# A change to a kernel

A Trainium2 kernel in Tile for eight cores. Each change is traced through the code before it is run; then its result is given, and at the end why.

## The inputs

From the reference program:

~~~python
kernel_name = 'mk_flamingo_gated_d1_seqx_r4_356c52'
~~~

The reference program's inputs, by name, type and shape, before any split over the cores:

~~~text
x: bfloat16 [32, 128, 512]
ctx_2048: bfloat16 [32, 128, 512]
g_xattn: bfloat16 [1]
g_ffn: bfloat16 [1]
L0_xattn_q_w: bfloat16 [512, 512]
L0_xattn_q_b: bfloat16 [512]
L0_xattn_k_w: bfloat16 [512, 512]
L0_xattn_k_b: bfloat16 [512]
L0_xattn_v_w: bfloat16 [512, 512]
L0_xattn_v_b: bfloat16 [512]
L0_xattn_k_img_w: bfloat16 [512, 512]
L0_xattn_k_img_b: bfloat16 [512]
L0_xattn_v_img_w: bfloat16 [512, 512]
L0_xattn_v_img_b: bfloat16 [512]
L0_xattn_o_w: bfloat16 [512, 512]
L0_xattn_o_b: bfloat16 [512]
L0_xattn_norm_q_w: bfloat16 [512]
L0_xattn_norm_k_w: bfloat16 [512]
L0_xattn_norm_k_img_w: bfloat16 [512]
L0_ffn_W_fc: bfloat16 [2048, 512]
L0_ffn_W_proj: bfloat16 [512, 2048]
~~~

## The kernel

This version passes the check below.

~~~python
from contextlib import ExitStack
import numpy as np
import concourse.tile as tile
from concourse import mybir
from concourse.libnrt import PhysicalAddress, get_dma_mask_from_physical, logical_to_physical_core_id
from concourse.masks import make_identity
F32 = mybir.dt.float32
BF16 = mybir.dt.bfloat16
ALU = mybir.AluOpType
ACTF = mybir.ActivationFunctionType
AX = mybir.AxisListType
ALL = ("core_a", "core_b", "hbm")
P = 128
NB = 4
D = 512
HID = 2048
ET_ = mybir.EngineType
SCALE = 1.0 / float(np.sqrt(32.0))
def input_shard_spec():
    return {
        "x": (ALL, None, None),
        "ctx_2048": (ALL, None, None),
        "L0_ffn_W_fc": (ALL, None),
        "L0_ffn_W_proj": (None, ALL),
    }
ORDER = """
xst0 sg1 xrs0 vps:hp xst1 xn0 ab1 tg1 as1 vec xrs1 xtp0:tp xn1:G xT0:A km0:s qm0:s sgs1 tg km1:hp ksq0 mask1
xtp1:hp qsq0 kn0:D xT1:D ktp0:u qn0:A sg2 kT0 qtp0:tp xst2 qm1:hp xst3 qT0:A S0 ksq1 xrs2 kn1:A qsq1 val1:G
M02 M03 M00 km2:u ksq2 vm2:s M01 vc2 xrs3 mtp0:tp kn2:A tpw1:hp neg0 qn1:D ST0 E00 qtp1:hp ktp1:tp E03 xn2:G
E02 mine1:D vm0:u ktp2:hp obt kT1 qT1:D E01 vc0 kT2 xtp2:tp xn3:G S1 M11 M10 L0:u xT2:A rLa0 res0 M13 M12
qm2:hp res3 U0:u rLb0 qsq2 aT0 vm1:hp mtp1:tp qn2:A xtp3:u neg1 xT3:A res1 qtp2:hp vc1 ST1 qT2:D E13 E12 send1
E11 as2 op0:hp E10 qm3:u x10 S2 qsq3 st0 M21 L1:tp km3:hp sgs2 vm3:s M23 M22 rLa1 qn3:A rs0 ksq3 rLb1 M20
qtp3:hp yn0:G vc3 mtp2:tp U1:u neg2 kn3:A ytp0:tp ST2 aT1 ktp3:hp yT0:A kT3 qT3:D op1:u E21 x11 E23 F03:hp E20
E22 ab2 R03 res2 st1 S3 M32 L2:u F01:hp F02:s rs1 yn1:G H03 rLa2 U2:u rLb2 M31 R02 R01 ytp1:tp F00:hp M30 M33
yT1:A mtp3:hp aT2 H02 op2:u neg3 R00 ST3 mask2 val2:D E33 E32 x12 E30 F13:hp H01 E31 F10:s R13 tpw2:tp st2
L3:u F11:s rs2 U3:hp rLa3 F12:hp G02:G mine2:D yn2:D rLb3 H00 G03:G H13 aT3 ytp2:hp G00:D R10 R11 yT2:A op3:u
G01:D F23:s G13:G fs0:hp x13 F22:s R12 H10 F20:s st3 G10:D send2 R23 rs3 yn3 fb0 ytp3:tp F21:s yT3:D H12 R20
sp0:hp R22 H20 R21 H11 F33:u F31:s R33 H22 G11:D H23 H21 G12:D F32:u G23:D ra0 F30:hp H33 R31 H31 G21:D r20
y00:hp G22:G R32 G20:G fs2:tp G31:D R30 y01:s fs1:hp H32 G33:D H30 o00 G30:G G32:D y11:hp fb2 fb1 fs3:tp o01
e01 sp1:u y10:s ra1 y21:hp fb3 sp2:tp sp3:u r21 o11 ra2 y20:s o10 e11 ra3 r22 o21 y31:hp e21 o20 e20 r23 o31
y30:s o30 e31 e30
"""
def kernel(tc, ins, outs):
    nc = tc.nc
    out = outs[0]
    x, ctx = ins["x"], ins["ctx_2048"]
    with (
        tc.sbuf_pool(name="const", bufs=1) as cp,
        tc.sbuf_pool(name="work", bufs=2) as wp,
        tc.psum_pool(name="ps", bufs=1) as pp,
        tc.manual_schedule(engines={ET_.PE, ET_.DVE, ET_.Activation, ET_.Pool}),
    ):
        def psum(tag, shape, name, dt=F32):
            return pp.tile(shape, dt, name=name, tag=tag, bufs={"tp": 1, "u": 1, "hp": 2, "s": 4}[tag])
        ctx2 = ctx.rearrange("b t d -> (b t) d")
        xv = x.rearrange("b t d -> t b d")
        ctxT = [cp.tile([P, 4, 256], BF16, name=f"ctxT{h}") for h in range(2)]
        wT = {nm: cp.tile([P, 4, 512], BF16, name="wT_" + nm) for nm in ("k_img_w", "v_img_w", "q_w", "o_w")}
        x_sb = [cp.tile([P, 2, D], BF16, name=f"x_sb{h}") for h in range(2)]
        wf = cp.tile([P, 2, 8, 64], BF16, name="wf")
        wpj = cp.tile([P, 4, 4, 64], BF16, name="wpj")
        wname = {"k": "k_img_w", "q": "q_w", "v": "v_img_w", "o": "o_w"}
        def load_wT(k):
            nc.sync.dma_start_transpose(out=wT[wname[k]][:], in_=ins["L0_xattn_" + wname[k]][:, :])
        vb_bc = cp.tile([P, D], BF16, name="vb_bc")
        ob_bc = cp.tile([P, D], BF16, name="ob_bc")
        kb_row = cp.tile([1, D], BF16, name="kb_row")
        qb_row = cp.tile([1, D], BF16, name="qb_row")
        nc.sync.dma_start_transpose(out=ctxT[0][:], in_=ctx2[0:256, :])
        nc.scalar.dma_start(out=wf[:], in_=ins["L0_ffn_W_fc"].rearrange("(j p) (g e) -> p j g e", p=P, e=64))
        nc.scalar.preload_act_table_set("natural_log_exp_and_others")
        nc.scalar.dma_start(out=x_sb[0][:], in_=xv[:, 0:2, :])
        load_wT("k")
        load_wT("q")
        nc.sync.dma_start(out=wpj[:], in_=ins["L0_ffn_W_proj"].rearrange("(c p) (g e) -> p c g e", p=P, e=64))
        load_wT("v")
        nc.sync.dma_start(out=vb_bc[:], in_=ins["L0_xattn_v_img_b"][None, :].to_broadcast((P, D)))
        nc.sync.dma_start(out=x_sb[1][:], in_=xv[:, 2:4, :])
        nc.sync.dma_start_transpose(out=ctxT[1][:], in_=ctx2[256:512, :])
        load_wT("o")
        nc.sync.dma_start(out=ob_bc[:], in_=ins["L0_xattn_o_b"][None, :].to_broadcast((P, D)))
        vrow = cp.tile([8, P], BF16, name="vrow")
        nc.gpsimd.dma_start(out=kb_row[:], in_=ins["L0_xattn_k_img_b"][None, :])
        for k, nm in ((1, "norm_k_img_w"), (0, "norm_q_w")):
            nc.gpsimd.dma_start(out=vrow[4 * k : 4 * k + 4, :], in_=ins["L0_xattn_" + nm].rearrange("(c p) -> c p", p=P))
        nc.gpsimd.dma_start(out=qb_row[:], in_=ins["L0_xattn_q_b"][None, :])
        ident = cp.tile([P, P], BF16, name="ident")
        make_identity(nc, ident[:])
        g_sb = cp.tile([P, 2], BF16, name="g_sb")
        nc.gpsimd.dma_start(out=g_sb[:, 0:1], in_=ins["g_xattn"][None, :].to_broadcast((P, 1)))
        nc.gpsimd.dma_start(out=g_sb[:, 1:2], in_=ins["g_ffn"][None, :].to_broadcast((P, 1)))
        ones = cp.tile([P, P], BF16, name="ones")
        nc.vector.memset(ones[:], 1.0)
        inv32 = cp.tile([P, 1], F32, name="inv32")
        nc.vector.memset(inv32[:], 1.0 / 32.0)
        eps_ln = cp.tile([P, 1], F32, name="eps_ln")
        nc.vector.memset(eps_ln[:], 1e-5)
        eps_rms = cp.tile([P, 1], F32, name="eps_rms")
        nc.vector.memset(eps_rms[:], 1e-6)
        eps_ffn = cp.tile([P, 1], F32, name="eps_ffn")
        nc.vector.memset(eps_ffn[:], float(np.finfo(np.float32).eps))
        Ms = []
        for b in range(NB):
            m = cp.tile([P, 4, P], BF16, name=f"M{b}")
            nc.vector.memset(m[:], 0.0)
            Ms.append(m)
        wps = psum("s", [P, 4, P], "warm")
        for k in range(12):
            nc.tensor.matmul(wps[:], lhsT=Ms[0][:, 0, :], rhs=Ms[0][:], start=True, stop=True)
        vecs = cp.tile([P, 8], F32, name="vecs")
        wqk = cp.tile([P, 4], F32, name="wqk")
        tg = cp.tile([P, 2], F32, name="tg")
        obias = cp.tile([P, D], F32, name="obias")
        x1 = [cp.tile([P, D], F32, name=f"x1_{b}") for b in range(NB)]
        xnT = [cp.tile([P, 4, P], BF16, name=f"xnT{b}") for b in range(NB)]
        kT = [cp.tile([P, 4, P], BF16, name=f"kT{b}") for b in range(NB)]
        qT = [cp.tile([P, 4, P], BF16, name=f"qT{b}") for b in range(NB)]
        V = [cp.tile([P, D], BF16, name=f"V{b}") for b in range(NB)]
        xn2T = [cp.tile([P, 4, P], BF16, name=f"xn2T{b}") for b in range(NB)]
        o_sb = [cp.tile([P, D], BF16, name=f"o_sb{b}") for b in range(NB)]
        mine1 = cp.tile([P, 2, 4, P], BF16, name="mine1")
        mine2 = cp.tile([P, 2, 4, P], BF16, name="mine2")
        every1 = cp.tile([P, 8, 1024], BF16, name="every1")
        every2 = cp.tile([P, 8, 1024], BF16, name="every2")
        W1 = every1[:].rearrange("p r (j c h) -> p r j c h", j=2, c=4)
        W2 = every2[:].rearrange("p r (j d) -> p r j d", j=2)
        def rstd_of(dst, src, eps, scale=1.0):
            nc.scalar.activation(out=dst, in_=src, func=ACTF.Ln, bias=eps, scale=scale)
            nc.scalar.activation(out=dst, in_=dst, func=ACTF.Exp, scale=-0.5)
        def small(name, w=1):
            return wp.tile([P, w], F32, name=name, tag=name, bufs=4)
        def copy(e, dst, src):
            if e == "A":
                nc.scalar.activation(out=dst, in_=src, func=ACTF.Copy)
            else:
                nc.vector.tensor_copy(out=dst, in_=src)
        ENG = {None: nc.vector, "D": nc.vector, "G": nc.gpsimd}
        xs = [x_sb[b // 2][:, b % 2, :] for b in range(NB)]
        T = {}
        ops = {}
        def op(f):
            ops[f.__name__] = f
            return f
        def transposed(src, t, name):
            tp = psum(t, [P, 4, P], name, BF16)
            for dk in range(4):
                nc.tensor.transpose(tp[:, dk, :], src[:, dk * P : (dk + 1) * P], ident[:])
            return tp
        def layernorm_stats(src, k):
            st = small("st", 6)
            nc.vector.bn_stats(out=st[:], in_=src)
            T[k] = small("mv", 2)
            nc.vector.bn_aggr(out=T[k][:], in_=st[:])
        def layernorm_rstd(k, kr):
            T[kr] = small("rs")
            rstd_of(T[kr][:], T[k][:, 1:2], eps_ln[:])
        def layernorm_apply(e, src, k, kr, kn):
            T[kn] = wp.tile([P, D], BF16, name="xn", tag="xn", bufs=3)
            ENG[e].tensor_scalar(out=T[kn][:], in0=src, scalar1=T[k][:, 0:1], scalar2=T[kr][:], op0=ALU.subtract, op1=ALU.mult)
        @op
        def vps(b, q, e, t):
            T["vps"] = psum(t, [P, 8], "vps", BF16)
            nc.tensor.transpose(T["vps"][:], vrow[:], ident[:8, :8])
        @op
        def vec(b, q, e, t):
            nc.vector.tensor_copy(out=vecs[:], in_=T["vps"][:])
            nc.vector.scalar_tensor_tensor(out=wqk[:], in0=vecs[:, 0:4], scalar=SCALE, in1=vecs[:, 4:8], op0=ALU.mult, op1=ALU.mult)
        @op
        def tga(b, q, e, t):
            nc.scalar.activation(out=tg[:], in_=g_sb[:], func=ACTF.Exp, scale=2.0)
        @op
        def tgd(b, q, e, t):
            nc.vector.tensor_scalar(out=tg[:], in0=tg[:], scalar1=1.0, scalar2=None, op0=ALU.add)
            nc.vector.reciprocal(out=tg[:], in_=tg[:])
            nc.vector.tensor_scalar(out=tg[:], in0=tg[:], scalar1=-2.0, scalar2=1.0, op0=ALU.mult, op1=ALU.add)
        @op
        def obt(b, q, e, t):
            nc.vector.tensor_scalar(out=obias[:], in0=ob_bc[:], scalar1=tg[:, 0:1], scalar2=None, op0=ALU.mult)
        @op
        def res(b, q, e, t):
            nc.gpsimd.tensor_tensor(out=x1[b][:], in0=xs[b], in1=obias[:], op=ALU.add)
        wsh = {1: wf, 2: wpj}
        mine = {1: mine1, 2: mine2}
        def bc(t):
            return t[:].unsqueeze(2).to_broadcast((P, 16, 64))
        def w3(k):
            return wsh[k][:].rearrange("p a g e -> p (a g) e")
        def w_act(k, nm, func):
            T[nm, k] = wp.tile([P, 16, 64], BF16, name=nm, tag=nm, bufs=2)
            nc.scalar.activation(out=T[nm, k][:], in_=w3(k), func=func)
        @op
        def ab(k, q, e, t):
            w_act(k, "ab", ACTF.Abs)
        @op
        def sg(k, q, e, t):
            w_act(k, "sg", ACTF.Sign)
        @op
        def wscale(k, q, e, t):
            asum = small("asum", 16)
            nc.vector.tensor_reduce(out=asum[:], in_=w3(k), axis=AX.X, op=ALU.add, apply_absolute_value=True)
            T["sc", k] = wp.tile([P, 16], BF16, name="sc", tag="sc", bufs=2)
            nc.vector.tensor_scalar(out=T["sc", k][:], in0=asum[:], scalar1=1.0 / 64.0, scalar2=1e-8, op0=ALU.mult, op1=ALU.max)
            T["th", k] = small("th", 16)
            nc.vector.tensor_scalar(out=T["th", k][:], in0=T["sc", k][:], scalar1=0.501953125, scalar2=None, op0=ALU.mult)
        @op
        def mask(k, q, e, t):
            nc.vector.tensor_tensor(out=T["ab", k][:], in0=T["ab", k][:], in1=bc(T["th", k]), op=ALU.is_gt)
        @op
        def sgs(k, q, e, t):
            nc.gpsimd.tensor_tensor(out=T["sg", k][:], in0=T["sg", k][:], in1=bc(T["sc", k]), op=ALU.mult)
        @op
        def val(k, q, e, t):
            ENG[e].tensor_tensor(out=T["ab", k][:], in0=T["ab", k][:], in1=T["sg", k][:], op=ALU.mult)
        @op
        def tpw(k, q, e, t):
            qv = T["ab", k][:].rearrange("p (j g) e -> p j (g e)", j=4 if k == 2 else 2)
            T["tpw", k] = psum(t, [P, 2, 4, P], "tpw", BF16)
            for j in range(2):
                for c in range(4):
                    src = qv[:, c, j * P : (j + 1) * P] if k == 2 else qv[:, j, c * P : (c + 1) * P]
                    nc.tensor.transpose(T["tpw", k][:, j, c, :], src, ident[:])
        @op
        def minew(k, q, e, t):
            copy(e, mine[k][:], T["tpw", k][:])
        @op
        def send(k, q, e, t):
            if k == 1:
                T["cc"] = outer.enter_context(tc.collective(replica_groups=[list(range(8))], shared_outs=[every1[:], every2[:]], sems=2))
            cc, every = T["cc"], every1 if k == 1 else every2
            cc.remote_dma_broadcast_einops(every[:], mine[k][:].rearrange("p j c h -> p (j c h)"), remote_sem=cc.sems[k - 1], repeat="R p f -> S p R f")
            cc.wait_inc(cc.sems[k - 1], 16, acquire=[every[:]])
            if k == 2:
                outer.close()
                T["cc"] = outer.enter_context(tc.collective(replica_groups=[list(range(8))], shared_outs=[t[:] for t in rcv.values()], sems=len(pieces)))
                T["sem"] = dict(zip(pieces, T["cc"].sems))
        @op
        def xst(b, q, e, t):
            layernorm_stats(xs[b], ("xmv", b))
        @op
        def xrs(b, q, e, t):
            layernorm_rstd(("xmv", b), ("xrs", b))
        @op
        def xn(b, q, e, t):
            layernorm_apply(e, xs[b], ("xmv", b), ("xrs", b), ("xn", b))
        @op
        def xtp(b, q, e, t):
            T["xtp", b] = transposed(T["xn", b], t, "xtp")
        @op
        def xT(b, q, e, t):
            copy(e, xnT[b][:], T["xtp", b][:])
        def proj(w, src, bias_row, t, name):
            ps = psum(t, [P, 512], name)
            nc.tensor.matmul(ps[:], lhsT=ones[0:1, :], rhs=bias_row[:], start=True, stop=False)
            for dk in range(4):
                nc.tensor.matmul(ps[:], lhsT=src[:, dk, :], rhs=w[:, dk, :], start=False, stop=dk == 3)
            return ps
        def ctx_of(b):
            return ctxT[b // 2][:, :, (b % 2) * P : (b % 2 + 1) * P]
        @op
        def km(b, q, e, t):
            T["km", b] = proj(wT["k_img_w"], ctx_of(b), kb_row, t, "km")
        @op
        def qm(b, q, e, t):
            T["qm", b] = proj(wT["q_w"], xnT[b], qb_row, t, "qm")
        def rms(k, kr):
            sq = wp.tile([P, D], BF16, name="sq", tag="sq", bufs=2)
            T[kr] = small("ssq")
            nc.scalar.activation(out=sq[:], in_=T[k][:], func=ACTF.Square, accum_out=T[kr][:])
            rstd_of(T[kr][:], T[kr][:], eps_rms[:], scale=1.0 / D)
        def rms_apply(e, k, kr, kn):
            T[kn] = wp.tile([P, D], BF16, name="kqn", tag="kqn", bufs=4)
            if e == "A":
                nc.scalar.activation(out=T[kn][:], in_=T[k][:], func=ACTF.Copy, scale=T[kr][:])
            else:
                nc.vector.tensor_scalar(out=T[kn][:], in0=T[k][:], scalar1=T[kr][:], scalar2=None, op0=ALU.mult)
        @op
        def ksq(b, q, e, t):
            rms(("km", b), ("kr", b))
        @op
        def qsq(b, q, e, t):
            rms(("qm", b), ("qr", b))
        @op
        def kn(b, q, e, t):
            rms_apply(e, ("km", b), ("kr", b), ("kn", b))
        @op
        def qn(b, q, e, t):
            rms_apply(e, ("qm", b), ("qr", b), ("qn", b))
        @op
        def ktp(b, q, e, t):
            T["ktp", b] = transposed(T["kn", b], t, "ktp")
        @op
        def qtp(b, q, e, t):
            T["qtp", b] = transposed(T["qn", b], t, "qtp")
        @op
        def kTo(b, q, e, t):
            nc.vector.tensor_tensor(out=kT[b][:], in0=T["ktp", b][:], in1=wqk[:].unsqueeze(2).to_broadcast((P, 4, P)), op=ALU.mult)
        @op
        def qTo(b, q, e, t):
            copy(e, qT[b][:], T["qtp", b][:])
        @op
        def vm(b, q, e, t):
            T["vm", b] = psum(t, [P, 512], "vm")
            for dk in range(4):
                nc.tensor.matmul(T["vm", b][:], lhsT=ctx_of(b)[:, dk, :], rhs=wT["v_img_w"][:, dk, :], start=dk == 0, stop=dk == 3)
        @op
        def vc(b, q, e, t):
            nc.vector.tensor_tensor(out=V[b][:], in0=T["vm", b][:], in1=vb_bc[:], op=ALU.add)
        @op
        def S(b, q, e, t):
            T["S", b] = [psum("s", [P, 4, P], "S") for _ in range(4)]
            for ob in range(4):
                for i in range(4):
                    r = slice(32 * i, 32 * i + 32)
                    nc.tensor.matmul(T["S", b][i][:, ob, :], lhsT=qT[b][r, ob, :], rhs=kT[b][r, ob, :], start=True, stop=True, tile_position=(32 * i, 0))
        @op
        def M(b, i, e, t):
            nc.vector.tensor_reduce(out=Ms[b][:, :, 32 * i : 32 * i + 1], in_=T["S", b][i][:], axis=AX.X, op=ALU.max, negate=True)
        @op
        def mtp(b, q, e, t):
            T["mtp", b] = psum(t, [P, 4, P], "mtp", BF16)
            for ob in range(4):
                nc.tensor.transpose(T["mtp", b][:, ob, :], Ms[b][:, ob, :], ident[:])
        @op
        def neg(b, q, e, t):
            T["neg", b] = wp.tile([P, 4, P], BF16, name="negm", tag="negm", bufs=2)
            nc.vector.tensor_copy(out=T["neg", b][:], in_=T["mtp", b][:])
        @op
        def ST(b, q, e, t):
            T["E", b] = wp.tile([P, 4, 4, P], BF16, name="E", tag="E", bufs=2)
            T["ST", b] = sts = [psum("s", [P, 4, P], "ST") for _ in range(4)]
            for i in range(4):
                nc.tensor.matmul(sts[i][:], lhsT=ones[32 * i : 32 * i + 1, :], rhs=T["neg", b][32 * i : 32 * i + 1, :, :], start=True, stop=False, tile_position=(32 * i, 0), skip_group_check=True)
            for ob in range(4):
                for i in range(4):
                    r = slice(32 * i, 32 * i + 32)
                    nc.tensor.matmul(sts[i][:, ob, :], lhsT=kT[b][r, ob, :], rhs=qT[b][r, ob, :], start=False, stop=True, tile_position=(32 * i, 0), skip_group_check=True)
        @op
        def E(b, i, e, t):
            nc.scalar.activation(out=T["E", b][:, i], in_=T["ST", b][i][:], func=ACTF.Exp)
        @op
        def L(b, q, e, t):
            T["L", b] = psum(t, [P, 4, P], "L")
            for i in range(4):
                nc.tensor.matmul(T["L", b][32 * i : 32 * i + 32, :, :], lhsT=ones[:, 0:32], rhs=T["E", b][:, i], start=True, stop=True, tile_position=(0, 32 * i))
        @op
        def U(b, q, e, t):
            T["U", b] = psum(t, [P, 4, P], "U")
            for ob in range(4):
                for i in range(4):
                    hd = ob * 4 + i
                    nc.tensor.matmul(T["U", b][32 * i : 32 * i + 32, ob, :], lhsT=V[b][:, 32 * hd : 32 * hd + 32], rhs=T["E", b][:, i, ob, :], start=True, stop=True, tile_position=(0, 32 * i))
        @op
        def rLa(b, q, e, t):
            T["rL", b] = wp.tile([P, 4, P], F32, name="rL", tag="rL", bufs=2)
            nc.scalar.activation(out=T["rL", b][:], in_=T["L", b][:], func=ACTF.Ln)
        @op
        def rLb(b, q, e, t):
            nc.scalar.activation(out=T["rL", b][:], in_=T["rL", b][:], func=ACTF.Exp, scale=-1.0)
        @op
        def aT(b, q, e, t):
            T["aT", b] = wp.tile([P, 4, P], BF16, name="aT", tag="aT", bufs=2)
            nc.vector.tensor_tensor(out=T["aT", b][:], in0=T["U", b][:], in1=T["rL", b][:], op=ALU.mult)
        @op
        def opj(b, q, e, t):
            T["op", b] = psum(t, [P, 512], "op")
            for ob in range(4):
                nc.tensor.matmul(T["op", b][:], lhsT=T["aT", b][:, ob, :], rhs=wT["o_w"][:, ob, :], start=ob == 0, stop=ob == 3)
        @op
        def x1o(b, q, e, t):
            nc.vector.scalar_tensor_tensor(out=x1[b][:], in0=T["op", b][:], scalar=tg[:, 0:1], in1=x1[b][:], op0=ALU.mult, op1=ALU.add)
        @op
        def st(b, q, e, t):
            layernorm_stats(x1[b][:], ("mv", b))
        @op
        def rs(b, q, e, t):
            layernorm_rstd(("mv", b), ("rs", b))
        @op
        def yn(b, q, e, t):
            layernorm_apply(e, x1[b][:], ("mv", b), ("rs", b), ("yn", b))
        @op
        def ytp(b, q, e, t):
            T["ytp", b] = transposed(T["yn", b], t, "ytp")
        @op
        def yT(b, q, e, t):
            copy(e, xn2T[b][:], T["ytp", b][:])
        @op
        def F(b, q, e, t):
            if ("h", b) not in T:
                T["h", b] = wp.tile([P, 16, P], BF16, name="h", tag="h", bufs=4)
                T["h2", b] = wp.tile([P, 16, P], BF16, name="h2", tag="h2", bufs=2)
            T["F", b, q] = psum(t, [P, 4, P], "F")
            for k in range(4):
                kk = 4 * q + k
                for dk in range(4):
                    nc.tensor.matmul(T["F", b, q][:, k, :], lhsT=W1[:, kk // 2, kk % 2, dk, :], rhs=xn2T[b][:, dk, :], start=dk == 0, stop=dk == 3)
        @op
        def R(b, q, e, t):
            T["R", b, q] = wp.tile([P, 4, P], BF16, name="hr", tag="hr", bufs=3)
            nc.scalar.activation(out=T["R", b, q][:], in_=T["F", b, q][:], func=ACTF.Relu)
        @op
        def H(b, q, e, t):
            nc.vector.tensor_tensor(out=T["h", b][:, 4 * q : 4 * q + 4, :], in0=T["R", b, q][:], in1=T["R", b, q][:], op=ALU.mult)
        @op
        def G(b, q, e, t):
            h = T["h", b][:, 4 * q : 4 * q + 4, :]
            ENG[e].tensor_tensor(out=T["h2", b][:, 4 * q : 4 * q + 4, :], in0=h, in1=h, op=ALU.mult)
        @op
        def fs(b, q, e, t):
            T["fs", b] = psum(t, [P, P], "fs")
            for k in range(16):
                g = k % 4
                nc.tensor.matmul(T["fs", b][32 * g : 32 * g + 32, :], lhsT=ones[:, 0:32], rhs=T["h2", b][:, k, :], start=k < 4, stop=k >= 12, tile_position=(0, 32 * g))
        @op
        def fb(b, q, e, t):
            T["fb", b] = wp.tile([P, P], F32, name="fb", tag="fb", bufs=2)
            nc.vector.tensor_copy(out=T["fb", b][:], in_=T["fs", b][:])
        @op
        def sp(b, q, e, t):
            T["sp", b] = psum(t, [P, 1], "sp")
            nc.tensor.matmul(T["sp", b][:], lhsT=T["fb", b][:], rhs=inv32[:], start=True, stop=True)
        @op
        def ra(b, q, e, t):
            T["r2", b] = small("r2")
            rstd_of(T["r2", b][:], T["sp", b][:], eps_ffn[:], scale=1.0 / HID)
        @op
        def r2(b, q, e, t):
            nc.vector.tensor_tensor(out=T["r2", b][:], in0=T["r2", b][:], in1=tg[:, 1:2], op=ALU.mult)
        @op
        def y(b, c, e, t):
            T["y", b, c] = psum(t, [P, 256], "y")
            for kk in range(16):
                nc.tensor.matmul(T["y", b, c][:], lhsT=T["h", b][:, kk, :], rhs=W2[:, kk // 2, kk % 2, 256 * c : 256 * c + 256], start=kk == 0, stop=kk == 15)
        @op
        def o(b, c, e, t):
            sl = slice(256 * c, 256 * c + 256)
            nc.vector.scalar_tensor_tensor(out=o_sb[b][:, sl], in0=T["y", b, c][:], scalar=T["r2", b][:], in1=x1[b][:, sl], op0=ALU.mult, op1=ALU.add)
        pieces = {(0, 1): (0, D), (1, 1): (0, D), (2, 0): (0, 256), (2, 1): (256, 512), (3, 0): (0, 256), (3, 1): (256, 512)}
        rcv = {k: cp.tile([P, 7, hi - lo], BF16, name=f"rcv{k[0]}{k[1]}") for k, (lo, hi) in pieces.items()}
        outv = out.rearrange("(r b) t d -> t r b d", r=8)
        @op
        def emit(b, c, e, t):
            lo, hi = pieces[b, c]
            cc, sm, dst = T["cc"], T["sem"][b, c], rcv[b, c]
            for arm in tc.SwitchCoreId([ET_.Pool, ET_.SP], n=128):
                rank = arm.logical % 8
                phys = [logical_to_physical_core_id(arm.logical - rank + r, arm.node_id_4, trn_type="TRN2") for r in range(8)]
                assert phys[rank] == arm.pa.phys
                masks = [get_dma_mask_from_physical(phys[r], phys[0]) for r in range(8)]
                if rank:
                    pa = PhysicalAddress.from_phys(phys[0], node_id=arm.node_id_4)
                    cc.remote_dma(dst[:, rank - 1, :], o_sb[b][:, lo:hi], remote_sem=sm, pid=pa.pnc, routing_id=pa.rid, dma_engine_mask=masks[rank])
                else:
                    if "entered" not in T or T["entered"] == (b, c):
                        T["entered"] = (b, c)
                        cc.wait_entry_barrier(synchronizes=[r[:] for r in rcv.values()])
                    cc.wait_inc(sm, sum(bin(m).count("1") for m in masks[1:]), acquire=[dst[:]])
                    nc.sync.dma_start(out=outv[:, 1:8, b, lo:hi], in_=dst[:])
            nc.sync.dma_start(out=outv[:, 0, b, lo:hi], in_=o_sb[b][:, lo:hi])
        alias = {"as": "wscale", "mine": "minew", "kT": "kTo", "qT": "qTo", "op": "opj", "x1": "x1o", "e": "emit"}
        whole = {"vps": "vps", "vec": "vec", "tg1": "tga", "tg": "tgd", "obt": "obt"}
        outer = ExitStack()
        for step in ORDER.split():
            nm, *opt = step.split(":")
            eng = next((v for v in opt if v in "DAG"), None)
            tag = next((v for v in opt if v in ("tp", "u", "hp", "s")), None)
            if nm in whole:
                ops[whole[nm]](0, 0, eng, tag)
                continue
            base = max((k for k in [*ops, *alias] if nm.startswith(k) and nm[len(k) :].isdigit()), key=len)
            idx = [int(v) for v in nm[len(base) :]]
            ops[alias.get(base, base)](idx[0], idx[1] if len(idx) > 1 else 0, eng, tag)
        outer.close()
~~~

## The check

Each version is built for the chip and then run in the instruction-level simulator with its race detector on. The run must end, and the outputs must be finite and agree with the reference within bounds. A version can fail by a data race, a semaphore race, a deadlock, NaN or inf, wrong values, a read of memory that it has not written, or a refusal by the build. The simulator fills memory that was never written with NaN and refuses most reads of bytes that still belong to an earlier tile. Tile gives a tile its slot at its first write; tiles of one tag take their slots in the order in which the code first writes them, while other ready work may be reordered; a deadlock over slots is found when the kernel is built.

## Change 1, to the kernel above

~~~diff
--- before.py
+++ after.py
@@ -24,21 +24,19 @@
         "L0_ffn_W_proj": (None, ALL),
     }
 ORDER = """
-xst0 sg1 xrs0 vps:hp xst1 xn0 ab1 tg1 as1 vec xrs1 xtp0:tp xn1:G xT0:A km0:s qm0:s sgs1 tg km1:hp ksq0 mask1
-xtp1:hp qsq0 kn0:D xT1:D ktp0:u qn0:A sg2 kT0 qtp0:tp xst2 qm1:hp xst3 qT0:A S0 ksq1 xrs2 kn1:A qsq1 val1:G
-M02 M03 M00 km2:u ksq2 vm2:s M01 vc2 xrs3 mtp0:tp kn2:A tpw1:hp neg0 qn1:D ST0 E00 qtp1:hp ktp1:tp E03 xn2:G
-E02 mine1:D vm0:u ktp2:hp obt kT1 qT1:D E01 vc0 kT2 xtp2:tp xn3:G S1 M11 M10 L0:u xT2:A rLa0 res0 M13 M12
-qm2:hp res3 U0:u rLb0 qsq2 aT0 vm1:hp mtp1:tp qn2:A xtp3:u neg1 xT3:A res1 qtp2:hp vc1 ST1 qT2:D E13 E12 send1
-E11 as2 op0:hp E10 qm3:u x10 S2 qsq3 st0 M21 L1:tp km3:hp sgs2 vm3:s M23 M22 rLa1 qn3:A rs0 ksq3 rLb1 M20
-qtp3:hp yn0:G vc3 mtp2:tp U1:u neg2 kn3:A ytp0:tp ST2 aT1 ktp3:hp yT0:A kT3 qT3:D op1:u E21 x11 E23 F03:hp E20
-E22 ab2 R03 res2 st1 S3 M32 L2:u F01:hp F02:s rs1 yn1:G H03 rLa2 U2:u rLb2 M31 R02 R01 ytp1:tp F00:hp M30 M33
-yT1:A mtp3:hp aT2 H02 op2:u neg3 R00 ST3 mask2 val2:D E33 E32 x12 E30 F13:hp H01 E31 F10:s R13 tpw2:tp st2
-L3:u F11:s rs2 U3:hp rLa3 F12:hp G02:G mine2:D yn2:D rLb3 H00 G03:G H13 aT3 ytp2:hp G00:D R10 R11 yT2:A op3:u
-G01:D F23:s G13:G fs0:hp x13 F22:s R12 H10 F20:s st3 G10:D send2 R23 rs3 yn3 fb0 ytp3:tp F21:s yT3:D H12 R20
-sp0:hp R22 H20 R21 H11 F33:u F31:s R33 H22 G11:D H23 H21 G12:D F32:u G23:D ra0 F30:hp H33 R31 H31 G21:D r20
-y00:hp G22:G R32 G20:G fs2:tp G31:D R30 y01:s fs1:hp H32 G33:D H30 o00 G30:G G32:D y11:hp fb2 fb1 fs3:tp o01
-e01 sp1:u y10:s ra1 y21:hp fb3 sp2:tp sp3:u r21 o11 ra2 y20:s o10 e11 ra3 r22 o21 y31:hp e21 o20 e20 r23 o31
-y30:s o30 e31 e30
+sg1 as1 ab1 sgs1 xst0 xrs0 xst1 xrs1 km0:s xn0 mask1 vps ksq0 xtp0 kn0:A xT0:D tg1 km1:x ksq1 xn1:G qm0:s vec
+ktp0 kn1:A val1:G as2 qsq0 qn0:A tg xtp1 xT1:D vm1:x kT0 xst2 xrs2 xst3 qm1:x qtp0 qsq1 ktp1 qT0:D xrs3 S0
+qn1:A sg2 vm0:x qtp1 kT1 M00 M01 M03 xn3:G xn2:G km2:x M02 qT1:A vc1 ab2 mtp0 S1 ksq2 neg0 km3:x tpw1 M11 M10
+M13 kn2:A sgs2 xtp2 M12 ST0 mine1:D ksq3 xT2:D kn3:A obt E00 mtp1 neg1 mask2 res1 qm2:x E02 E03 E01 send1 vc0
+ktp2 qsq2 ktp3 kT3 qn2:D ST1 E12 vm3:x kT2 E10 qtp2 E13 val2:G L0 res0 E11 xtp3 qT2:D S2 L1 vc3 M20 U0 rLa0
+rLb0 xT3:A M21 M23 tpw2 M22 rLa1 qm3:x mine2:A U1 rLb1 aT0 mtp2 aT1 op0 neg2 qsq3 x10 ST2 st0 vm2:x qn3:A E21
+E22 rs0 E23 E20 vc2 yn0:D op1 qtp3 ytp0 qT3:A yT0:A x11 L2 st1 U2 S3 rLa2 M33 M32 F02:x M30 res2 F00:x rs1 M31
+F03:s R00 H00 yn1:D mtp3 rLb2 R03 R02 neg3 aT2 F01:x H03 ST3 H02 R01 ytp1 G02:D yT1:D op2 H01 x12 E31 E33 E32
+send2 F11:s G00:D res3 E30 G01:D F13:s L3 G03:G st2 fs0:s R11 U3 rs2 F12:s H11 F10:x rLa3 yn2:D rLb3 R12 R13
+ytp2 G11:G R10 aT3 fb0 op3 yT2:D H12 sp0 F22:s x13 st3 ra0 R22 F23:s F20:x rs3 R23 yn3 G12:G r20 ytp3 R20
+yT3:D F21:s F30:x H10 H13 H23 H20 R21 y01:s R30 G20:D H30 F31:x F33:x H21 F32:x H22 G23:G R33 G13:G G30:G R32
+H33 G22:G H32 G32:D R31 H31 y00:s G33:D G21:D G10:G y11:s o01 fs1:s o00 G31:G fs2:x fb1 fs3:x fb2 e01 sp1
+y10:x ra1 fb3 r21 sp3 sp2 y21:x ra3 ra2 o11 y30:x o10 r23 r22 e11 o21 y20:x y31:x o30 o20 e21 e30 o31 e20 e31
 """
 def kernel(tc, ins, outs):
     nc = tc.nc
@@ -51,7 +49,7 @@
         tc.manual_schedule(engines={ET_.PE, ET_.DVE, ET_.Activation, ET_.Pool}),
     ):
         def psum(tag, shape, name, dt=F32):
-            return pp.tile(shape, dt, name=name, tag=tag, bufs={"tp": 1, "u": 1, "hp": 2, "s": 4}[tag])
+            return pp.tile(shape, dt, name=name, tag=tag or "x", bufs=4)
         ctx2 = ctx.rearrange("b t d -> (b t) d")
         xv = x.rearrange("b t d -> t b d")
         ctxT = [cp.tile([P, 4, 256], BF16, name=f"ctxT{h}") for h in range(2)]
@@ -64,8 +62,10 @@
             nc.sync.dma_start_transpose(out=wT[wname[k]][:], in_=ins["L0_xattn_" + wname[k]][:, :])
         vb_bc = cp.tile([P, D], BF16, name="vb_bc")
         ob_bc = cp.tile([P, D], BF16, name="ob_bc")
-        kb_row = cp.tile([1, D], BF16, name="kb_row")
-        qb_row = cp.tile([1, D], BF16, name="qb_row")
+        kb_row = cp.tile([P, D], BF16, name="kb_row")
+        nc.vector.memset(kb_row[:], 0.0)
+        qb_row = cp.tile([P, D], BF16, name="qb_row")
+        nc.vector.memset(qb_row[:], 0.0)
         nc.sync.dma_start_transpose(out=ctxT[0][:], in_=ctx2[0:256, :])
         nc.scalar.dma_start(out=wf[:], in_=ins["L0_ffn_W_fc"].rearrange("(j p) (g e) -> p j g e", p=P, e=64))
         nc.scalar.preload_act_table_set("natural_log_exp_and_others")
@@ -80,10 +80,10 @@
         load_wT("o")
         nc.sync.dma_start(out=ob_bc[:], in_=ins["L0_xattn_o_b"][None, :].to_broadcast((P, D)))
         vrow = cp.tile([8, P], BF16, name="vrow")
-        nc.gpsimd.dma_start(out=kb_row[:], in_=ins["L0_xattn_k_img_b"][None, :])
+        nc.gpsimd.dma_start(out=kb_row[0:1, :], in_=ins["L0_xattn_k_img_b"][None, :])
         for k, nm in ((1, "norm_k_img_w"), (0, "norm_q_w")):
             nc.gpsimd.dma_start(out=vrow[4 * k : 4 * k + 4, :], in_=ins["L0_xattn_" + nm].rearrange("(c p) -> c p", p=P))
-        nc.gpsimd.dma_start(out=qb_row[:], in_=ins["L0_xattn_q_b"][None, :])
+        nc.gpsimd.dma_start(out=qb_row[0:1, :], in_=ins["L0_xattn_q_b"][None, :])
         ident = cp.tile([P, P], BF16, name="ident")
         make_identity(nc, ident[:])
         g_sb = cp.tile([P, 2], BF16, name="g_sb")
@@ -250,7 +250,7 @@
             copy(e, xnT[b][:], T["xtp", b][:])
         def proj(w, src, bias_row, t, name):
             ps = psum(t, [P, 512], name)
-            nc.tensor.matmul(ps[:], lhsT=ones[0:1, :], rhs=bias_row[:], start=True, stop=False)
+            nc.tensor.matmul(ps[:], lhsT=ones[:], rhs=bias_row[:], start=True, stop=False)
             for dk in range(4):
                 nc.tensor.matmul(ps[:], lhsT=src[:, dk, :], rhs=w[:, dk, :], start=False, stop=dk == 3)
             return ps
@@ -441,6 +441,7 @@
         def emit(b, c, e, t):
             lo, hi = pieces[b, c]
             cc, sm, dst = T["cc"], T["sem"][b, c], rcv[b, c]
+            nc.sync.dma_start(out=outv[:, 0, b, lo:hi], in_=o_sb[b][:, lo:hi])
             for arm in tc.SwitchCoreId([ET_.Pool, ET_.SP], n=128):
                 rank = arm.logical % 8
                 phys = [logical_to_physical_core_id(arm.logical - rank + r, arm.node_id_4, trn_type="TRN2") for r in range(8)]
@@ -455,14 +456,13 @@
                         cc.wait_entry_barrier(synchronizes=[r[:] for r in rcv.values()])
                     cc.wait_inc(sm, sum(bin(m).count("1") for m in masks[1:]), acquire=[dst[:]])
                     nc.sync.dma_start(out=outv[:, 1:8, b, lo:hi], in_=dst[:])
-            nc.sync.dma_start(out=outv[:, 0, b, lo:hi], in_=o_sb[b][:, lo:hi])
         alias = {"as": "wscale", "mine": "minew", "kT": "kTo", "qT": "qTo", "op": "opj", "x1": "x1o", "e": "emit"}
         whole = {"vps": "vps", "vec": "vec", "tg1": "tga", "tg": "tgd", "obt": "obt"}
         outer = ExitStack()
         for step in ORDER.split():
             nm, *opt = step.split(":")
             eng = next((v for v in opt if v in "DAG"), None)
-            tag = next((v for v in opt if v in ("tp", "u", "hp", "s")), None)
+            tag = next((v for v in opt if v in ("x", "s")), None)
             if nm in whole:
                 ops[whole[nm]](0, 0, eng, tag)
                 continue
~~~

### Trace

1. The diff, hunk by hunk.
 - `ORDER`: a new sequence of steps. Every queue in `manual_schedule` (PE, DVE, Activation, Pool) gets a new order, and many steps change engine suffix (for example `G10:D` becomes `G10:G`, `G31:D` becomes `G31:G`, `G20:G` becomes `G20:D`).
 - `psum`: four tags (1, 1, 2, 4 buffers) become two, `x` (the default) and `s`, with 4 each.
 - `kb_row`, `qb_row`: [1, 512] becomes [128, 512], zeroed by VectorE.
 - The two bias loads now target `[0:1, :]`.
 - `proj`: the bias matmul takes `lhsT=ones[:]` and the whole row tile, K=128 instead of K=1.
 - `emit`: the core's own output DMA moves in front of the `SwitchCoreId` block.
 - Parser: tags accepted are `x` and `s`.
 - Unchanged: the `wp` pools, among them `h2` with `bufs=2`, `hr` with 3, `h` with 4, `xn` with 3.

2. PSUM space. Two tags of 4 slots, one bank each, take 8 banks. The largest tile is `tpw`, [P, 2, 4, P] in bf16: 1024 × 2 = 2048 bytes, exactly one bank. The Trainium skill gives 8 banks of 2 KiB per partition. It fits.

3. Bias rows. Is the sum still the bias? `ones[:]` is all 1.0, row 0 of `kb_row` is the bias, and rows 1..127 are 0.0 from `nc.vector.memset(kb_row[:], 0.0)`. The product is 1·bias + 127·0 on each output row. The memset precedes the DMA into row 0 in the code, and the two overlap in a tracked tile, so the DMA is ordered after it. Values agree, and no unwritten row is read. A [1, D] tile already reserved its bytes on all partitions, so there is no SBUF growth.

4. Parser. Does `x` or `s` get taken for an engine? `"x" in "DAG"` and `"s" in "DAG"` are both false. Steps without a tag get `tag or "x"`. `tg1` is caught by `whole`; `x10` resolves to `x1` with index 0; `r20` to `r2`. Names resolve.

5. Slots of tag `s`, first trips. `warm` takes one, km0 a second, qm0 a third. S0 needs four: the free one, then warm's (no reader), km0's (`ksq0`, `kn0:A` stand earlier), qm0's (`qsq0 qn0:A` earlier). S1 follows M00, M01, M03, M02. ST0 follows M12, the last of the M1 group. ST1 follows E01, S2 follows E11, ST2 follows M22, S3 follows E20, ST3 follows M31 and R03. Each new tile comes after its predecessor's reader in program order, so these do not block.

6. Slots of tag `x`, first trips. vps, xtp0, km1 and ktp0 fill four. xtp1 and vm1 need two of them freed: xtp0 is read by `xT0:D`, and vps by `vec`, which stands before `ktp0`. These close.

7. Pool `xn`, 3 slots: xn0, xn1, xn3 in order, then xn2 needs one freed. `xtp0` reads xn0 much earlier on PE. Closed by that step. `kqn` with 4: kn0, kn1, qn0, qn1, then kn2 needs kn0, read by `ktp0`, already listed.

8. Pool `h2`, 2 slots. `T["h2", b] = wp.tile(..., bufs=2)`, written by `G`, read only by `fs`. A tile takes its slot at its first `G`. First writes in the new order:
 - b=0: `G02:D`, then `G00:D`, `G01:D`, `G03:G`; released by `fs0:s`.
 - b=1: `G11:G`, later `G12:G`, `G13:G`, `G10:G`; released by `fs1:s`.
 - b=2: `G20:D`, later `G23:G`, `G22:G`, `G21:D`; released by `fs2:x`.
 - b=3: `G30:G`, later `G32:D`, `G33:D`, `G31:G`; released by `fs3:x`.
 The b=0 tile is in the first slot and b=1 in the second. `G20:D` reuses the first slot, since `fs0:s` stands well before it. So far nothing blocks.

9. Where does the b=3 tile get a slot? The order at that place reads `R30 G20:D H30 F31:x F33:x H21 F32:x H22 G23:G R33 G13:G G30:G R32` and then `H33 G22:G H32 G32:D R31 H31 y00:s G33:D G21:D G10:G y11:s o01 fs1:s o00 G31:G fs2:x`. At `G30:G` both slots are held, by h2 of b=1 and b=2. One must be freed by `fs1` or `fs2`, and both stand later.

10. Could the reader run anyway, since PE is another engine? `fs1` reads `T["h2", b][:, k, :]` for k = 0..15 of b=1, so it needs k = 0..3, written by `G10`. That step is now `G10:G`: `ENG["G"]` is `nc.gpsimd`. On the Pool queue the order is G23, G13, G30, G22, G10, G31. G30 waits for a slot, and G10 stands behind G30 on the same queue. Taking `fs2` instead does not help: it needs `G22:G`, also behind G30 on Pool, and it follows `fs1` on PE. The cycle is G30 → slot of h2[1] → fs1 → G10 → Pool order → G30.

11. Can reordering break the cycle? `manual_schedule(engines={..., ET_.Pool})` names Pool and PE, so their queues keep the written order. Is there an earlier `G10` anywhere? The only one is after `G21:D`. The old order avoided this: all four `G1*` steps stood before `G31:D`, the first b=3 write, so `fs1` could free the slot while only DVE waited. The suspicion stands.

12. Remaining places. In `emit`, the own-part DMA reads `o_sb[b][:, lo:hi]`, written by the `o` steps: e01 with piece (0, D) comes after o01 and o00, e11 after o11 and o10, and e20, e21, e30, e31 each after their own `o`. It writes `outv[:, 0, ...]`, disjoint from `1:8`. `send1` precedes `send2`, and the first emit follows `send2`, so `T["sem"]` exists. `hr` with 3 slots is walked only as far as H following R on DVE; it does not alter step 10.

13. Weighing. The bias change, tags and emit move are sound on the printed lines. The `h2` cycle depends on no timing: two slots, both held, and the write that must precede either release sits behind the waiting write on Pool. It should be found when slots are assigned at the build, before any value is computed. The forecast is a deadlock.

Verdict before the run: it deadlocks (chance of passing: 4 in 100).

### Result

The version deadlocked.

~~~text
concourse.bass_interp.DeadlockException: Deadlock detected!
Tile h2_1226 (needed by I-1328, InstTensorTensor from kernel.py::406) is waiting for a slot of tag 'h2' (without tag= or offset=, a tile's tag is its name) of pool 'work' (bufs=2); all of that tag's slots are held by h2_1129, h2_975.
If the tiles on a line above must be live at the same time, raise bufs= for their tag or give some of them another tag.
Core 0, ins I-1332, InstTensorTensor from kernel.py::406 deadlocked waiting for instruction I-1328, InstTensorTensor from kernel.py::406 to start in instruction I-1332
Core 0, ins I-1337, InstTensorTensor from kernel.py::402 deadlocked waiting for instruction I-1334, InstTensorTensor from kernel.py::406 to start in instruction I-1337
Core 0, ins I-1355, InstTensorTensor from kernel.py::406 deadlocked waiting for instruction I-1337, InstTensorTensor from kernel.py::402 to start in instruction I-1355
Core 0, ins I-1356, InstTensorTensor from kernel.py::406 deadlocked waiting for instruction I-1355, InstTensorTensor from kernel.py::406 to start in instruction I-1356
Core 0, ins I-1375, InstTensorScalarPtr from kernel.py::436 deadlocked waiting for instruction I-1356, InstTensorTensor from kernel.py::406 to start in instruction I-1375
Core 0, ins I-1377, InstMatmult from kernel.py::412 deadlocked waiting for instruction I-1357, InstTensorTensor from kernel.py::406 to complete in instruction I-1377
Core 0, ins I-1378, InstMatmult from kernel.py::412 deadlocked waiting for instruction I-1357, InstTensorTensor from kernel.py::406 to complete in instruction I-1378
Core 0, ins I-1378, InstMatmult from kernel.py::412 deadlocked waiting for instruction I-1377, InstMatmult from kernel.py::412 to start in instruction I-1378
Core 0, ins I-1379, InstMatmult from kernel.py::4
~~~

## Why change 1 failed

Another version passed the same check. Against the failing version:

~~~diff
--- before.py
+++ after.py
@@ -387,7 +387,7 @@
         def F(b, q, e, t):
             if ("h", b) not in T:
                 T["h", b] = wp.tile([P, 16, P], BF16, name="h", tag="h", bufs=4)
-                T["h2", b] = wp.tile([P, 16, P], BF16, name="h2", tag="h2", bufs=2)
+                T["h2", b] = wp.tile([P, 16, P], BF16, name="h2", tag="h2", bufs=4)
             T["F", b, q] = psum(t, [P, 4, P], "F")
             for k in range(4):
                 kk = 4 * q + k
~~~

The message says that `h2_1226`, needed by I-1328 from the `tensor_tensor` in `G`, waits for a slot of tag `h2` with `bufs=2`, both held by `h2_1129` and `h2_975`. Only `fs` reads this tile, so a slot comes free only after its block's `fs`. Block 2 reuses block 0's slot after `fs0:s`. At `G30:G` the holders are then likely blocks 1 and 2.

`fs1` needs all four `G1*` steps, and `fs2` all four `G2*` steps. In the order `G23:G R33 G13:G G30:G ... G22:G ... G10:G`, both `G22:G` and `G10:G` stand behind `G30:G` on Pool, which `manual_schedule` keeps in written order. So G30 waits for a slot, the slot waits for fs1 or fs2, and those wait for G10 or G22, which wait for G30. The message's chain fits: I-1332 waits for I-1328 to start, and the matmul I-1377 waits for I-1357 to complete; these are likely `G22`, `G30`, `fs1` and `G10`.

The rule, that a tile takes its slot at first write, comes from the check's text; that both slots are held by other tiles comes from the message. The repair's `bufs=4` gives each of the four blocks its own slot. No `h2` tile ever waits, which cures the cycle. In the first kernel `G31:D` is block 3's first write, and it stands after `fs2:tp` and all of block 2's `G` steps.

On a chip. The build stops while the instructions are being ordered, so no program exists and nothing reaches a chip.

The trace in hindsight. The forecast was right. Steps 8 to 10 decided it: two `h2` slots, both held at `G30:G`, and `G10:G` behind it on Pool; the chain printed in the message agrees. Step 11 misplaces the old protection: "so `fs1` could free the slot". In that order `G22:G R32 G20:G fs2:tp G31:D R30 y01:s fs1:hp` puts `fs2` first on PE, with `G23`, `G21`, `G22` and `G20` all written before `G31:D`; block 2's slot is the one that frees first. The conclusion is unaffected. Step 12 leaves the `hr` pool unfinished, and step 7 does not walk the `yn` tiles that share tag `xn`; the passing version, which differs only in `bufs=4` for `h2`, settles that neither blocks.

To carry over. When a manual order is rewritten, check each pool tag with fewer slots than tiles: at the first write that needs a reused slot, every write the releasing reader needs must not stand behind it on the same in-order queue.
